# A change to a kernel

A Trainium2 kernel in raw Bass. Each change is traced through the code before it is run; then its result is given, and at the end why.

## The inputs

From the reference program:

~~~python
kernel_name = 'mk_recurrent_d2_jaxref_r8_0e49ab'
~~~

The reference program's inputs, by name, type and shape:

~~~text
L0_attn_x: float32 [4, 1024, 128]
L0_attn_w_attn: float32 [384, 128]
L0_attn_w_proj: float32 [128, 128]
L0_ffn_weight: float32 [128, 128]
L0_ffn_alpha: float32 [1]
L0_ffn_bias: float32 [128]
L1_attn_W_in: float32 [384, 128]
L1_attn_W_out: float32 [128, 128]
L1_ffn_router_w: float32 [8, 128]
L1_ffn_router_b: float32 [8]
L1_ffn_w1: float32 [8, 512, 128]
L1_ffn_b1: float32 [8, 512]
L1_ffn_w2: float32 [8, 128, 512]
L1_ffn_b2: float32 [8, 128]
L1_ffn_ln_w: float32 [128]
L1_ffn_ln_b: float32 [128]
~~~

## The kernel

This version passes the check below. Parts that the changes do not touch are left out, as marked.

~~~python
from contextlib import ExitStack
import concourse.bass as bass
import numpy as np
from concourse import mybir
F32 = mybir.dt.float32
F16 = mybir.dt.float16
BF16 = mybir.dt.bfloat16
ALU = mybir.AluOpType
ACT = mybir.ActivationFunctionType
AX = mybir.AxisListType
P = 128
B, T, C = 4, 1024, 128
NT = B * T // P
TAUS = T // P
H, D = 16, 8
W = 64
NG = 4
NPAIR = H // 2
VW = 32
EPS0 = 1e-5
IL = 4
NEG = -1e30
ORD = 5
SW = C + H
E, FF = 8, 512
# ... lines 26 to 30 left out
INV = float(D) ** -0.5
# ... lines 32 to 35 left out
PARTS = [(0, 0), (1, 0), (0, 1)]
SLOT = 512
BLK = SLOT // P
PASSES = (2 * B * T - E) // SLOT + E
LEAD = 4
# ... lines 41 to 47 stand in the diff
    def __init__(self, t, m):
        self.static = isinstance(t, int)
        if self.static:
            t, m = (4 * t + m) // 4, (4 * t + m) % 4
        self.t, self.m = t, m
        self.batch = m % 4
        self.tau = t + m // 4
        self.index = t * 4 + m
        self.exists = not self.static or 0 <= self.index < NT
        self.first = self.static and self.tau == 0
    def before(self, lag):
        return Tile(self.t, self.m - lag)
# ... lines 60 to 62 left out
    def __init__(self, sem, per=1):
        self.sem, self.per = sem, per
    def wait(self, engine, tile, k=None):
        if tile.static and tile.index < 0:
            return
        k = self.per if k is None else k
        if tile.static and tile.index >= NT:
            tile, k = Tile(TAUS - 1, 3), self.per
        engine.wait_ge(self.sem, tile.count(self.per, k))
# ... lines 72 to 81 left out
def after(engine, sem, value):
    if value > 0:
        engine.wait_ge(sem, value)
def turn(engine, sem):
    engine.sem_inc(sem, 1)
def program(nc, x, proj_w, ffn_w, alpha, bias0, out_w, rope, eye, win_max, win_exp, pair_sel,
            router_w, router_b, cheb_w, cheb_out_w, tri, descend, earlier, slot_tab, experts_w, b1, b2, ln_w, ln_b, out):
    ctx = ExitStack()
    with ctx:
        def sb(name, shape, dt=F32):
            return ctx.enter_context(nc.sbuf_tensor(name, shape, dt))
        def bank(name, shape, dt=F32):
            return ctx.enter_context(nc.psum_tensor(name, shape, dt))
        def sem(name):
            return ctx.enter_context(nc.semaphore(name))
        def stage(name, per=1):
            return Stage(sem(name), per)
        x_all = sb("x_all", [P, NT, C])
        xn1_all = sb("xn1_all", [P, NT, C])
        xn1t_all = sb("xn1t_all", [P, NT, P])
        logits = sb("logits", [P, NT, 8])
        alpha_sb = sb("alpha_sb", [P, 1])
        bias0_sb = sb("bias0_sb", [P, C])
        wo = sb("wo", [P, C])
        rope_sb = sb("rope_sb", [P, TAUS, 2 * D])
        eye_sb = sb("eye_sb", [P, P])
# ... lines 108 to 114 left out
        half_sb = sb("half_sb", [P, 1])
# ... lines 116 to 118 left out
        xn, xnt, xn1, xn1t = (early[:, 4 * P * i:4 * P * i + 4 * P].rearrange("p (b c) -> p b c", b=4) for i in range(4))
# ... lines 120 to 129 left out
        rot = sb("rot", [P, 2, 2, 2 * C])
        xs = sb("xs", [P, 4, 2 * H, 4, D], F16)
# ... lines 132 to 140 left out
        sg = sb("sg", [P, C])
        stats1 = sb("stats1", [P, 4, 6])
        mv1 = sb("mv1", [P, 4, 2])
        rstd1 = sb("rstd1", [P, 4, 2])
# ... lines 145 to 151 left out
        b2_sb = sb("b2_sb", [E, C])
        lnw_sb = sb("lnw_sb", [P, C])
        lnb_sb = sb("lnb_sb", [P, C])
# ... lines 155 to 172 left out
        rs = sb("rs", [P, 8, NT])
        cwt = sb("cwt", [E, 2, B, P])
# ... lines 175 to 178 left out
        pr = sb("pr", [P, ORD, SW])
        nd, oc, oct_ = yts[:, 0:SW], yn, ynt
        dn = sb("dn", [P, 2, H])
# ... lines 182 to 188 stand in the diff
        q_ps = bank("q_ps", [P, 2 * NG, P], F16)
        t_ps = bank("t_ps", [P, 4, P])
        y_ps = bank("y_ps", [P, 4, P])
# ... lines 192 to 198 stand in the diff
        xin = xin.rearrange("p (i k c) -> p i k c", i=2, k=BLK)
        xg16 = xg16.rearrange("p (i s t) -> p i s t", i=2, s=2)
        ysb = vd[:, :, :, :, :].rearrange("p a b i w -> p (a b i w)")[:, FB * B * P:FB * B * P + 2 * BLK * C].rearrange("p (i k c) -> p i k c", i=2, k=BLK)
        s1_all = xn1t_all
        hid = [pexp[:, :, :, :].rearrange("p j a b -> p (j a b)"),
               vd[:, :, :, :, :].rearrange("p a b i w -> p (a b i w)")[:, 0:FB * B * P]]
        hid = [a.bitcast(F16).rearrange("p (s f t) -> p s f t", s=2, f=FB) for a in hid]
# ... lines 206 to 213 stand in the diff
        cc_ps = [y_ps[:, :, :].rearrange("p a b -> p (a b)"), q_ps[:, :, :].rearrange("p a b -> p (a b)").bitcast(F32)]
        o_ps = p_ps[:, 3 * C:4 * C]
        xt_ps = t_ps[:, :, :].rearrange("p a b -> p (a b)").bitcast(F16)
        count_ps = y_ps[:, 2:4, :].rearrange("p a b -> p (a b)")
        xbuf = nc.dram_tensor("xbuf", (BLOCKS * SLOT, 2 * C), F16, kind="Internal").ap()
        ybuf = nc.dram_tensor("ybuf", (BLOCKS * SLOT, C), F32, kind="Internal").ap()
# ... lines 220 to 233 left out
        s_gathered = [sem(f"s_gathered{n}") for n in range(TAUS)]
# ... lines 235 to 245 left out
        s_turn_pool, s_turn_dve = sem("s_turn_pool"), sem("s_turn_dve")
        xn_transposed = stage("xn_transposed")
        projected = stage("projected")
        qk_transposed = stage("qk_transposed")
# ... lines 250 to 253 left out
        y_transposed = stage("y_transposed")
        yn_transposed = stage("yn_transposed")
        out_projected = stage("out_projected")
        xn1_transposed = stage("xn1_transposed")
        routed = stage("routed")
        xnt_copied = stage("xnt_copied")
        high_ready = stage("high_ready")
# ... lines 261 to 266 left out
        xn1t_copied = stage("xn1t_copied")
# ... lines 268 to 271 left out
        rotated = stage("rotated", 6)
        gate_in_ready = stage("gate_in_ready")
        y_normed = stage("y_normed", 2)
        gate_steps = stage("gate_steps", 8)
        xn1_ready = stage("xn1_ready")
        logits_ready = stage("logits_ready")
        rstd_ready = stage("rstd_ready", 2)
        parts_doubled = stage("parts_doubled", 2)
        values_kept = stage("values_kept")
        rstd1_ready = stage("rstd1_ready", 2)
        xn1_stored = stage("xn1_stored", 4)
# ... lines 283 to 291 left out
        s_bias_summed = sem("s_bias_summed")
# ... lines 293 to 301 left out
        s_oc_copied = sem("s_oc_copied")
        s_s1_copied = sem("s_s1_copied")
        s_cw_copied = sem("s_cw_copied")
# ... lines 305 to 311 stand in the diff
        s_gate = sem("s_gate")
        s_result = sem("s_result")
        s_low = sem("s_low")
        s_rstd2 = sem("s_rstd2")
        block = ctx.enter_context(nc.Block())
        @block.sync
        def _(sp):
            xv = x.rearrange("b (t p) c -> p t b c", p=P)
            xo = x_all[:, :, :].rearrange("p (t b) c -> p t b c", b=B)
            weights = [(wp[:, 0:3 * C], proj_w), (wraw[:, :], ffn_w), (alpha_sb[:, :], alpha), (bias0_sb[:, :], bias0),
                       (wo[:, :], out_w), (rope_sb[:, :, :], rope), (eye_sb[:, :], eye), (rw[:, :], router_w),
# ... lines 323 to 337 left out
            for buf, sem_, zeros in ((xbuf, s_zeroed, zero_sb[:, :]), (ybuf, s_y_zeroed, zero_sb[:, :].bitcast(F32))):
# ... lines 339 to 384 left out
            for n in range(TAUS):
                sp.wait_ge(s_result, n + 1)
                sp.dma_start(out.rearrange("b (t p) c -> p t b c", p=P)[:, n, :, :], res[n % 2]).then_inc(s_out[n % 2], 16)
            sp.wait_ge(s_out[0], 16 * TAUS // 2)
            sp.wait_ge(s_out[1], 16 * TAUS // 2)
        @block.gpsimd
        def _(pool):
# ... lines 392 to 399 left out
            def send(rows):
                for i in range(sent[0], sent[0] + rows):
# ... lines 402 to 404 left out
                            pool.wait_ge(s_slots, g + 1)
                    pool.wait_ge(xn1_stored.sem, 4 * (n + 1))
# ... lines 407 to 413 stand in the diff
                    nc.gpsimd.tensor_copy(xn1_all[:, l4.index, :].rearrange("p (a b) -> p a b", b=IL), xn1[:, l4.batch, :].rearrange("p (b a) -> p a b", b=IL)).then_inc(xn1_stored.sem, 1)
                    turn(pool, s_turn_pool)
                    nc.gpsimd.tensor_copy(x16[:, l4.index, 0:C].rearrange("p (a b) -> p a b", b=IL), xn1[:, l4.batch, :].rearrange("p (b a) -> p a b", b=IL)).then_inc(xn1_stored.sem, 1)
# ... lines 417 to 422 stand in the diff
                    turn(pool, s_turn_pool)
                    nc.gpsimd.tensor_copy(vd[:, n.batch, 0, :, :], vd[:, n.batch, 2, :, :]).then_inc(values_kept.sem, 1)
                    send(first)
                    high_ready.wait(pool, n)
                    qk_transposed.wait(pool, n.before(4))
                    turn(pool, s_turn_pool)
                    nc.gpsimd.tensor_copy(xs[:, n.batch, 0:H, 2, :], xs[:, n.batch, 0:H, 0, :]).then_inc(parts_doubled.sem, 1)
                    turn(pool, s_turn_pool)
                    nc.gpsimd.tensor_copy(xs[:, n.batch, H:2 * H, 1, :], xs[:, n.batch, H:2 * H, 0, :]).then_inc(parts_doubled.sem, 1)
                if head.exists:
                    stats_ready.wait(pool, head)
                    turn(pool, s_turn_pool)
# ... lines 435 to 444 stand in the diff
                    blocks = bass.ds(l3.index * 2, 2)
                    weights_split.wait(pool, l3.before(1))
                    turn(pool, s_turn_pool)
                    nc.gpsimd.tensor_copy(split_sb[:, :, 0, :], experts_sb[:, blocks, :]).then_inc(weights_split.sem, 1)
                    weights_split.wait(pool, l3, 1)
                    turn(pool, s_turn_pool)
                    nc.gpsimd.tensor_tensor(split_sb[:, :, 1, :], experts_sb[:, blocks, :], split_sb[:, :, 0, :], ALU.subtract).then_inc(weights_split.sem, 1)
                    weights_split.wait(pool, l3, 2)
# ... lines 453 to 479 stand in the diff
                for k in range(4):
                    step(Tile(t, k))
# ... lines 482 to 484 left out
            step(Tile(TAUS, 0), 2, 1)
            step(Tile(TAUS, 1), 0, 1)
            step(Tile(TAUS, 2))
            step(Tile(TAUS, 3))
            send(10)
            step(Tile(TAUS, 4))
            send(6)
            step(Tile(TAUS, 5))
            send(2 * NT - sent[0])
            for i in range(PASSES):
# ... lines 495 to 506 stand in the diff
                n, l2, l3, l4 = (head.before(i) for i in (1, 3, 4, 6))
                def exponentials(j):
                    scored.wait(act, l2, j + 1)
                    weighted.wait(act, l2.before(1), j + 1)
                    nc.scalar.activation(pexp[:, j, :, :], e_ps[j % 2][:, :, :], ACT.Exp,
                                         scale=float(D) ** -0.5).then_inc(exp_ready.sem, 1)
                if l3.exists:
                    gate_in_ready.wait(act, l3)
                    gate_steps.wait(act, l3.before(1), 1)
                    nc.scalar.activation(ez[:, :], z[:, l3.batch, :], ACT.Tanh, scale=0.5).then_inc(gate_exp_ready.sem, 1)
# ... lines 517 to 539 stand in the diff
                        for a in range(2):
# ... lines 541 to 546 stand in the diff
                    yn_transposed.wait(act, l3)
                    out_projected.wait(act, l3.before(1))
                    nc.scalar.copy(ynt[:, :], t_ps[:, 3, :]).then_inc(ynt_copied.sem, 1)
                if l2.exists:
                    exponentials(3)
                if n.exists:
                    scored.wait(act, n.before(4))
                    qk_copied.wait(act, n.before(4))
                    nc.scalar.copy(kt[:, n.batch, :, 0:W], kt[:, n.batch, :, P:W + P]).then_inc(qk_copied.sem, 1) if not n.first else \
                        nc.scalar.copy(kt[:, n.batch, :, 0:W], kt[:, n.batch, :, 0:W]).then_inc(qk_copied.sem, 1)
                    qk_transposed.wait(act, n)
                    nc.scalar.copy(qt[:, n.batch, :, :], q_ps[:, 0:NG, :]).then_inc(qk_copied.sem, 1)
                    qk_copied.wait(act, n, 1)
                    nc.scalar.copy(kt[:, n.batch, :, W:W + P], q_ps[:, NG:2 * NG, :]).then_inc(qk_copied.sem, 1)
                if l2.exists:
                    weighted.wait(act, l2)
                    y_transposed.wait(act, l2.before(1))
                    nc.scalar.copy(yts[:, :], y_ps[:, 0:2, :].rearrange("p a b -> p (a b)")).then_inc(yt_copied.sem, 1)
# ... lines 565 to 569 left out
            nc.scalar.mul(w_in[:, 0:2 * C], w_in[:, 0:2 * C], INV * R1).then_inc(s_scaled, 1)
            act.wait_ge(s_chosen, 3)
            nc.scalar.activation(rs[:, 5, :], rs[:, 4, :], ACT.Exp).then_inc(s_route_exp, 1)
            act.wait_ge(s_late_weights, 16 * 9)
            weighted.wait(act, Tile(TAUS, 0))
            values_kept.wait(act, Tile(TAUS, 0))
# ... lines 576 to 621 left out
            def y_copy(i):
# ... lines 623 to 626 left out
                nc.scalar.copy(ysb[:, i % 2, :, :], d_ps[i % 2]).then_inc(s_y_copied, 1)
# ... lines 628 to 650 left out
                    rows_copy(i + 2)
            oc_copy(NT - 1)
# ... lines 653 to 667 stand in the diff
            pe.wait_ge(s_cleared, 1)
            nc.tensor.matmul(t_ps[:, 0, 0:1], ones_sb[:, :], wsum[:, 0:1], start=True, stop=True).then_inc(s_abs_summed, 1)
# ... lines 670 to 672 left out
            def count(g):
# ... lines 674 to 676 left out
                yt_copied.wait(pe, Tile(5, 0) if g == 0 else Tile(TAUS - 1, 3))
# ... lines 678 to 680 left out
                for k in range(1, n + 1):
                    last = nc.tensor.matmul(count_ps[:, k * E:(n + 1) * E], onesb_sb[:, :], columns[:, 0:(n + 1 - k) * E],
                                            start=False, stop=k == n)
                last.then_inc(s_counted, 1)
                counted[0] = g + 1
            def window(n, j):
                c = j // 2
                ps = m_ps[j % 2]
                maxima_ready.wait(pe, n.before(1), 3 + j) if j < 2 else maxima_ready.wait(pe, n, j - 1)
# ... lines 690 to 692 left out
            def max_scores(n, j):
# ... lines 694 to 697 left out
                for g in range(NG):
                    for a in range(2):
                        r = 32 * (2 * jp + a)
                        last = nc.tensor.matmul(ps[W * a:W * a + W, g, lo:P],
# ... lines 702 to 715 left out
            def scores(n, j):
                jp, gg = j // 2, j % 2
                ps = e_ps[j % 2]
                for i in range(2):
                    g = 2 * gg + i
                    for a in range(2):
# ... lines 722 to 727 left out
                        last = nc.tensor.matmul(o[:, P + W:2 * P], k[:, 2 * W:3 * W], q[:, W:P], start=False, stop=True, skip_group_check=True)
                last.then_inc(scored.sem, 1)
            def weigh(n, j):
# ... lines 731 to 734 left out
                yt_copied.wait(pe, n.before(1))
                for part in range(3):
                    for i in range(2):
# ... lines 738 to 746 left out
                        else:
                            last = nc.tensor.matmul(o[:, W:P], v[:, 2, :], w[:, P + W:2 * P], start=False, stop=True, skip_group_check=True)
                last.then_inc(weighted.sem, 1)
            def step(head):
                n, l1, l2, l3, l4 = (head.before(i) for i in (1, 2, 3, 4, 6))
                if l1.exists:
                    window(l1, 0)
                    window(l1, 1)
                if l2.exists:
                    offsets(l2, 0)
                if l1.exists:
                    max_scores(l1, 0)
                    max_scores(l1, 1)
                if l2.exists:
                    scores(l2, 0)
                logits_ready.wait(pe, l4.before(1))
# ... lines 763 to 768 stand in the diff
                if l2.exists:
                    offsets(l2, 1)
                    scores(l2, 1)
                    weigh(l2, 0)
                if n.exists:
                    xnt_copied.wait(pe, n)
# ... lines 775 to 783 stand in the diff
                    nc.tensor.transpose(t_ps[:, 3, :], yts[:, P:2 * P], eye_sb[:, :]).then_inc(y_transposed.sem, 1)
                if l1.exists:
                    window(l1, 2)
                    window(l1, 3)
                if l2.exists:
                    offsets(l2, 2)
                if l1.exists:
                    max_scores(l1, 2)
                    max_scores(l1, 3)
                if l2.exists:
# ... lines 794 to 800 stand in the diff
                if n.exists:
                    rotated.wait(pe, n)
                    parts_doubled.wait(pe, n)
                    high_ready.wait(pe, n)
                    qk_copied.wait(pe, l1)
                    if n.static and n.index == 0:
                        pe.wait_ge(s_masks, 16 * 9)
                    for i in range(2 * NG):
                        last = nc.tensor.transpose(q_ps[:, i, :], xs[:, n.batch, 4 * i:4 * i + 4, :, :].rearrange("p h s d -> p (h s d)"),
                                                   eye16_sb[:, :])
                    last.then_inc(qk_transposed.sem, 1)
                if l4.exists:
                    xnt_copied.wait(pe, n)
                    xn1t_copied.wait(pe, l4)
                    ynt_copied.wait(pe, l3)
                    nc.tensor.matmul(t_ps[:, 1, 0:8], xn1t[:, l4.batch, :], rw[:, :], start=True, stop=True).then_inc(routed.sem, 1)
                if l3.exists:
                    ynt_copied.wait(pe, l3)
                    rotated.wait(pe, n, 3)
                    values_placed.wait(pe, n)
                    gate_in_ready.wait(pe, n)
                    nc.tensor.matmul(p_ps[:, 0:C], ynt[:, :], wo[:, :], start=True, stop=True).then_inc(out_projected.sem, 1)
                if l2.exists:
                    scores(l2, 3)
                if l1.exists:
                    maxima_ready.wait(pe, l1)
                    ynt_copied.wait(pe, l3)
                    for c in range(2):
                        last = nc.tensor.transpose(tb_ps[0:NPAIR, c * P:c * P + P], mneg[:, l1.batch, c, :], eyeb_sb[:, :])
# ... lines 830 to 870 left out
            def transpose_rows(i):
# ... lines 872 to 875 left out
                for part in range(2):
                    for k in range(BLK):
                        at = part * SLOT + k * P
                        last = nc.tensor.transpose(xt_ps[:, at:at + P], xin[:, i % 2, k, part * C:part * C + C], eye16_sb[:, :])
                last.then_inc(s_rows_transposed, 1)
            def up(i, f):
# ... lines 882 to 887 left out
                for k, (a, b) in enumerate(PARTS):
                    last = nc.tensor.matmul(u_ps[f % 2], wb1[:, i % 2, f, a, :], xg16[:, i % 2, b, :], start=k == 0, stop=k == len(PARTS) - 1)
                last.then_inc(s_hidden, 1)
            def down(i, b):
# ... lines 892 to 896 left out
                for f in range(FB):
                    for k, (w, x) in enumerate(PARTS):
                        last = nc.tensor.matmul(d_ps[i % 2][:, b, :], hid[i % 2][:, x, f, b * P:b * P + P], wb2[:, i % 2, f, w, :],
# ... lines 900 to 929 left out
            def bias_terms(n):
                after(pe, s_cw_copied, n - 1)
                for b in range(B):
# ... lines 933 to 946 stand in the diff
            nc.vector.memset(half_sb[:, :], -0.5)
            nc.vector.memset(onesb_sb[:, :], 1.0)
# ... lines 949 to 952 left out
            nc.vector.memset(xs[:, :, :, 3, :], 0.0)
# ... lines 954 to 961 left out
            nc.vector.tensor_reduce(wsum[:, 0:1], wraw[:, :], AX.X, ALU.add, apply_absolute_value=True).then_inc(s_ternary_steps, 1)
            dve.wait_ge(s_abs_summed, 1)
            nc.vector.tensor_scalar(wsum[:, 1:2], t_ps[:, 0, 0:1], 1.0 / (C * C), 0.7, ALU.mult, ALU.mult).then_inc(s_ternary_steps, 1)
            dve.wait_ge(s_ternary_steps, 2)
            nc.vector.tensor_scalar(wneg[:, :], wraw[:, :], -1.0, wsum[:, 1:2], ALU.mult, ALU.is_gt).then_inc(s_ternary_steps, 1)
            dve.wait_ge(s_ternary_steps, 3)
            nc.vector.scalar_tensor_tensor(wneg[:, :], wraw[:, :], wsum[:, 1:2], wneg[:, :], ALU.is_gt, ALU.subtract).then_inc(s_ternary_steps, 1)
            dve.wait_ge(s_ternary_steps, 4)
            nc.vector.tensor_scalar(wp[:, 3 * C:4 * C], wneg[:, :], alpha_sb[:, 0:1], None, ALU.mult).then_inc(s_ternary_steps, 1)
            def maxima(n, j):
                max_scored.wait(dve, n, j + 1)
                max_transposed.wait(dve, n.before(4))
# ... lines 974 to 987 stand in the diff
                    turn(dve, s_turn_dve)
                    nc.vector.bn_stats(stats[:, head.batch, :], x_all[:, head.index, :]).then_inc(stats_ready.sem, 1)
                    stats_ready.wait(dve, head, 1)
# ... lines 991 to 1005 stand in the diff
                    qk = p_ps[:, 0:2 * C].rearrange("p (h e f) -> p h e f", e=2, f=D // 2)
                    ra = rot[:, r, 0, :].rearrange("p (h d) -> p h d", d=D)
                    rbt = rot[:, r, 1, :].rearrange("p (h e f) -> p h e f", e=2, f=D // 2)
                    cos = rope_sb[:, n.tau, 0:D].unsqueeze(1).to_broadcast([P, 2 * H, D])
                    high_ready.wait(dve, n.before(2))
                    nc.vector.tensor_tensor(ra, p_ps[:, 0:2 * C].rearrange("p (h d) -> p h d", d=D), cos, ALU.mult).then_inc(rotated.sem, 1)
# ... lines 1012 to 1024 stand in the diff
                    y_normed.wait(dve, l3, 1)
                    nc.vector.tensor_tensor(yn[:, :].rearrange("p (i a d) -> p i a d", a=2, d=D), yv[:, :, :, 0:8],
                                            rden[:, :].rearrange("p (i a) -> p i a", a=2).unsqueeze(3).to_broadcast([P, NPAIR, 2, D]),
                                            ALU.mult).then_inc(y_normed.sem, 1)
                if l1.exists:
                    maxima(l1, 2)
                if n.exists:
                    high_ready.wait(dve, n)
                    rv = rot[:, r, 0, :].rearrange("p (h d) -> p h d", d=D)
                    nc.vector.tensor_tensor(xs[:, n.batch, 0:H, 1, :], rv[:, 0:H, :], xs[:, n.batch, 0:H, 0, :], ALU.subtract).then_inc(rotated.sem, 1)
                    nc.vector.tensor_tensor(xs[:, n.batch, H:2 * H, 2, :], rv[:, H:2 * H, :], xs[:, n.batch, H:2 * H, 0, :], ALU.subtract).then_inc(rotated.sem, 1)
                if l3.exists:
                    gate_exp_ready.wait(dve, l3)
                    nc.vector.scalar_tensor_tensor(gd[:, :], ez[:, :], 1.0, z[:, l3.batch, :], ALU.add, ALU.mult).then_inc(gate_steps.sem, 1)
                if l1.exists:
                    maxima(l1, 3)
                if l3.exists:
                    out_projected.wait(dve, l3)
                    gate_steps.wait(dve, l3, 1)
                    nc.vector.scalar_tensor_tensor(sg[:, :], p_ps[:, 0:C], 0.5, gd[:, :], ALU.mult, ALU.mult).then_inc(gate_steps.sem, 1)
                    gate_steps.wait(dve, l3, 2)
                    nc.vector.tensor_tensor(x_all[:, l3.index, :], x_all[:, l3.index, :], sg[:, :], ALU.add).then_inc(gate_steps.sem, 1)
                    gate_steps.wait(dve, l3, 3)
                    turn(dve, s_turn_dve)
                    nc.vector.bn_stats(stats1[:, l3.batch, :], x_all[:, l3.index, :]).then_inc(gate_steps.sem, 1)
                if l1.exists:
                    max_transposed.wait(dve, l1)
                    scored.wait(dve, l1.before(4))
# ... lines 1053 to 1055 left out
                    for a in range(2):
                        nc.vector.tensor_copy(mm_sb[W + 32 * a:W + 32 * a + NPAIR, l1.batch, :].rearrange("p (r c q) -> p r c q", r=2, c=2),
                                              mt[:, a, :, :].unsqueeze(1).to_broadcast([NPAIR, 2, 2, W])).then_inc(maxima_placed.sem, 1)
                if head.exists:
                    rstd_ready.wait(dve, head)
                    xn_transposed.wait(dve, head.before(4))
                    nc.vector.tensor_scalar(xn[:, head.batch, :], x_all[:, head.index, :], mv[:, head.batch, 0:1], rstd[:, head.batch, 1:2],
                                            ALU.subtract, ALU.mult).then_inc(xn_ready.sem, 1)
                if l4.exists:
                    routed.wait(dve, l4)
                    max_transposed.wait(dve, l1)
                    nc.vector.tensor_tensor(logits[:, l4.index, :], t_ps[:, 1, 0:8], rb[:, :], ALU.add).then_inc(logits_ready.sem, 1)
                if l3.exists:
# ... lines 1069 to 1074 stand in the diff
                ins.then_inc(s_route_steps, 1)
                dve.wait_ge(s_route_steps, route[0])
            def wide(ap, n=NT):
                return ap.unsqueeze(2).to_broadcast([P, n, E])
            def choose(g):
# ... lines 1080 to 1095 left out
                nc.vector.tensor_tensor(ms[:, g, 0:n, :], rt[:, 0, lo:hi, :], rt[:, 1, lo:hi, :], ALU.add).then_inc(s_chosen, 1)
# ... lines 1097 to 1112 left out
            def owners():
# ... lines 1114 to 1127 left out
                nc.vector.tensor_tensor(owner[:, 1, :], rk[0:1, PASSES:2 * PASSES], passes, ALU.add).then_inc(s_owner, 1)
            for n in range(8):
                step(Tile(0, n))
            dve.wait_ge(s_x[2], 16 * (TAUS - 2))
# ... lines 1132 to 1151 left out
            def weights_of_two():
                dve.wait_ge(s_route_exp, 1)
                link(nc.vector.tensor_scalar(rs[:, 6, :], rs[:, 5, :], 1.0, None, ALU.add))
                link(nc.vector.reciprocal(rs[:, 7, :], rs[:, 6, :]))
                link(nc.vector.tensor_tensor(rs[:, 6, :], rs[:, 5, :], rs[:, 7, :], ALU.mult))
# ... lines 1157 to 1163 stand in the diff
                nc.vector.tensor_scalar(t[:, 0, :, 0:C], p_ps[:, 0:2 * C].rearrange("p (a c) -> p a c", a=2), R1 * CLIP, -R1 * CLIP,
                                        ALU.min, ALU.max).then_inc(s_clipped, 1)
            def cheb_keys(c):
                at = [keys_steps(c)]
                def done(ins, wait=True):
                    at[0] += 1
                    ins.then_inc(s_keys, 1)
                    if wait:
                        dve.wait_ge(s_keys, at[0])
# ... lines 1173 to 1186 left out
            def cheb_out(c):
                at = [CHEB2 * c]
                def done(ins, wait=True):
                    at[0] += 1
                    ins.then_inc(s_outs, 1)
                    if wait:
                        dve.wait_ge(s_outs, at[0])
# ... lines 1194 to 1204 left out
                done(nc.vector.tensor_tensor(oc[:, :].rearrange("p (h d) -> p h d", d=D), nd[:, 0:C].rearrange("p (h d) -> p h d", d=D),
                                             dn[:, 1, :].unsqueeze(2).to_broadcast([P, H, D]), ALU.mult))
# ... lines 1207 to 1210 left out
            for c in range(NT):
                if c + 1 < NT:
                    cheb_keys(c + 1)
                if c + 2 < NT:
                    clip(c + 2)
# ... lines 1216 to 1264 stand in the diff
    inv = (1.0 / np.float32(10000.0) ** (np.arange(0, D, 2, dtype=np.float32) / np.float32(D))).astype(np.float32)
    ang = np.outer(np.arange(T, dtype=np.float32), inv).astype(np.float32)
    cos, sin = np.cos(ang), np.sin(ang)
    rope = np.concatenate([cos, cos, sin, -sin], 1).astype(np.float32).reshape(TAUS, P, 2 * D).transpose(1, 0, 2)
    q, k = np.arange(W)[:, None], np.arange(W)[None, :]
    before, own = np.where(k >= q, 0, NEG), np.where(k <= q, 0, NEG)
    win_max = np.tile(np.concatenate([before, own], 1)[:, None, :], (2, NG, 1))
    win_exp = np.concatenate([own.T, before.T, before.T, own.T], 1)
# ... lines 1273 to 1322 left out
~~~

## The check

Each version is built for the chip and then run in the instruction-level simulator with its race detector on. The run must end, and the outputs must be finite and agree with the reference within bounds. A version can fail by a data race, a semaphore race, a deadlock, NaN or inf, wrong values, a read of memory that it has not written, or a refusal by the build. The simulator fills memory that was never written with NaN and refuses most reads of bytes that still belong to an earlier tile. The race detector takes semaphore waits and drains, with what follows from them, as order. Queue order serves between TensorE's matmuls and transposes, except in the row-tile case below; on another engine it does not order a compute instruction's write after an earlier compute instruction's read, whatever the distance. It also counts as data races, when nothing orders them, two engines on one PSUM bank and 32-partition quadrant, reads included; two matmuls from different row tiles of one tiling mode into one bank and quadrant; and two Pool instructions in which different Q7 cores both read or both write the same 16 partitions, the cores being counted from each operand's start partition. A wait on an engine's compute instruction covers its earlier compute instructions. Most reads of SBUF or PSUM bytes last written under another tensor's name are refused, padding included.

## Change 1, to the kernel above

~~~diff
--- before.py
+++ after.py
@@ -41,7 +41,7 @@
 GROUPS = [(0, 14), (14, 28), (28, 32)]
 REGION = B * T
 BLOCKS = PASSES - 1 + E * E - 2 * B * T // SLOT + 1
-GATE = 5
+GATE = 4
 assert LEAD + PASSES < NT
 TCOLS = 2 * E * E + PASSES
 class Tile:
@@ -182,7 +182,6 @@
         stats2 = sb("stats2", [P, B, 6])
         mv2 = sb("mv2", [P, 2, B, 2])
         rstd2 = sb("rstd2", [P, 2, 2, B])
-        eps2_sb = sb("eps2_sb", [P, B])
         m_ps = [bank(f"m_ps{i}", [P, NG, P]) for i in range(2)]
         e_ps = [bank(f"e_ps{i}", [P, 2, 2 * P]) for i in range(2)]
         p_ps = bank("p_ps", [P, 4 * C])
@@ -192,7 +191,7 @@
         tb_ps = t_ps[:, :, :].rearrange("p a b -> p (a b)").bitcast(BF16)
         carry = early[0:1, 0:B * ORD * SW].rearrange("p (b w) -> p b w", b=B)
         last_sb = early[:, 0:2 * ORD * SW].rearrange("p (b w) -> p b w", b=2)
-        y2, e2, res0, acc0 = (xs[:, i, :, :, :].rearrange("p h s d -> p (h s d)").bitcast(F32).rearrange("p (b c) -> p b c", b=B)
+        y2, e2, res0, y3 = (xs[:, i, :, :, :].rearrange("p h s d -> p (h s d)").bitcast(F32).rearrange("p (b c) -> p b c", b=B)
                               for i in range(4))
         cheb = early1[:, :].rearrange("p (m j w) -> p j m w", m=5, j=ORD)
         xin, xg16 = (xs[:, 2 * i:2 * i + 2, :, :, :].rearrange("p b h s d -> p (b h s d)") for i in range(2))
@@ -206,8 +205,8 @@
         gel = [rot[:, i, :, :].rearrange("p a b -> p (a b)") for i in range(2)] + \
               [qt[:, 2 * i:2 * i + 2, :, :].rearrange("p b g t -> p (b g t)").bitcast(F32) for i in range(2)]
         w16 = experts_sb[:, :, :].bitcast(F16).rearrange("p k (s c) -> p k s c", s=2)
-        res1, acc1 = (gel[i].rearrange("p (b c) -> p b c", b=B) for i in range(2))
-        res, acc = [res0, res1], [acc0, acc1]
+        res1 = gel[0].rearrange("p (b c) -> p b c", b=B)
+        res, y2 = [res0, res1], [y2, y3]
         yg = experts_sb
         u_ps = [m_ps[i][:, :, :].rearrange("p a b -> p (a b)") for i in range(2)]
         d_ps = [e_ps[i][:, :, :].rearrange("p a (h b) -> p (a h) b", b=P) for i in range(2)]
@@ -305,7 +304,8 @@
         s_tanh = sem("s_tanh")
         s_keys = sem("s_keys")
         s_outs = sem("s_outs")
-        s_biased = sem("s_biased")
+        s_weighed = sem("s_weighed")
+        s_normed2 = sem("s_normed2")
         s_mixed = sem("s_mixed")
         s_stats2 = sem("s_stats2")
         s_spread = sem("s_spread")
@@ -407,7 +407,7 @@
                     nc.gpsimd.indirect_dma_start(xbuf, bass.IndirectOffsetOnAxis(ap=slots[:, k, n:n + 1], axis=0), x16[:, n, :], None).then_inc(s_scattered, 16)
                 sent[0] += rows
             def step(head, first=0, second=0):
-                n, l3, l5, l4 = (head.before(i) for i in (1, 4, 5, 6))
+                n, l3, l4 = (head.before(i) for i in (1, 4, 6))
                 if l4.exists:
                     xn1_ready.wait(pool, l4)
                     turn(pool, s_turn_pool)
@@ -417,6 +417,9 @@
                     xn1_stored.wait(pool, l4, 2)
                     turn(pool, s_turn_pool)
                     nc.gpsimd.tensor_tensor(x16[:, l4.index, C:2 * C], xn1_all[:, l4.index, :], x16[:, l4.index, 0:C], ALU.subtract).then_inc(xn1_stored.sem, 1)
+                    xn1t_copied.wait(pool, l4)
+                    turn(pool, s_turn_pool)
+                    nc.gpsimd.tensor_copy(xn1t_all[:, l4.index, :], xn1t[:, l4.batch, :]).then_inc(xn1_stored.sem, 1)
                 if n.exists:
                     weighted.wait(pool, n.before(4))
                     values_placed.wait(pool, n.before(4))
@@ -435,10 +438,6 @@
                     nc.gpsimd.tensor_scalar(rstd[:, head.batch, 0:1], mv[:, head.batch, 1:2], EPS0, None, ALU.add).then_inc(rstd_ready.sem, 1)
                     rstd_ready.wait(pool, head, 1)
                     nc.gpsimd.tensor_tensor(rstd[:, head.batch, 1:2], rstd[:, head.batch, 0:1], half_sb[:, 0:1], ALU.pow).then_inc(rstd_ready.sem, 1)
-                if l4.exists:
-                    xn1t_copied.wait(pool, l4)
-                    turn(pool, s_turn_pool)
-                    nc.gpsimd.tensor_copy(xn1t_all[:, l4.index, :], xn1t[:, l4.batch, :]).then_inc(xn1_stored.sem, 1)
                 if l3.exists:
                     if l3.static and l3.index == 0:
                         pool.wait_ge(s_experts, 16 * E)
@@ -453,27 +452,24 @@
                     turn(pool, s_turn_pool)
                     nc.gpsimd.tensor_copy(w16[:, blocks, :, :], split_sb[:, :, :, :]).then_inc(weights_split.sem, 1)
                     send(second)
-                if l5.exists:
-                    gate_steps.wait(pool, l5, 8)
+                    gate_steps.wait(pool, l3, 8)
                     turn(pool, s_turn_pool)
-                    nc.gpsimd.tensor_scalar(rstd1[:, l5.batch, 0:1], mv1[:, l5.batch, 1:2], 1.0 / C, EPS0, ALU.mult, ALU.add).then_inc(rstd1_ready.sem, 1)
-                    rstd1_ready.wait(pool, l5, 1)
-                    nc.gpsimd.tensor_tensor(rstd1[:, l5.batch, 1:2], rstd1[:, l5.batch, 0:1], half_sb[:, 0:1], ALU.pow).then_inc(rstd1_ready.sem, 1)
+                    nc.gpsimd.tensor_scalar(rstd1[:, l3.batch, 0:1], mv1[:, l3.batch, 1:2], 1.0 / C, EPS0, ALU.mult, ALU.add).then_inc(rstd1_ready.sem, 1)
+                    rstd1_ready.wait(pool, l3, 1)
+                    nc.gpsimd.tensor_tensor(rstd1[:, l3.batch, 1:2], rstd1[:, l3.batch, 0:1], half_sb[:, 0:1], ALU.pow).then_inc(rstd1_ready.sem, 1)
             def low_parts(i):
                 for f in range(FB):
                     pool.wait_ge(s_gelu, 2 * (FB * i + f) + 2)
                     after(pool, s_pass_done, i - 1)
                     nc.gpsimd.tensor_tensor(hid[i % 2][:, 1, f, :], gel[f], hid[i % 2][:, 0, f, :], ALU.subtract).then_inc(s_low, 1)
             def gather(n):
-                for b in range(B):
-                    for k in range(2):
-                        nc.gpsimd.indirect_dma_start(yg[:, 2 * (B * n + b) + k, :], None, ybuf,
+                for k in range(2):
+                    for b in range(B):
+                        nc.gpsimd.indirect_dma_start(yg[:, (2 * n + k) * B + b, :], None, ybuf,
                                                      bass.IndirectOffsetOnAxis(ap=slots[:, k, B * n + b:B * n + b + 1], axis=0)).then_inc(s_gathered[n], 16)
-            def deviation(n):
-                pool.wait_ge(s_spread, B * (n + 1))
-                nc.gpsimd.tensor_tensor(rstd2[:, n % 2, 0, :], mv2[:, n % 2, :, 1], eps2_sb[:, :], ALU.add).then_inc(s_rstd2, 1)
-                pool.wait_ge(s_rstd2, 2 * n + 1)
-                nc.gpsimd.tensor_tensor(rstd2[:, n % 2, 1, :], rstd2[:, n % 2, 0, :], half_sb[:, 0:1].to_broadcast([P, B]), ALU.pow).then_inc(s_rstd2, 1)
+            def inverse_root(n):
+                pool.wait_ge(s_rstd2, 3 * n + 1)
+                nc.gpsimd.tensor_tensor(rstd2[:, n % 2, 0, :], rstd2[:, n % 2, 0, :], half_sb[:, 0:1].to_broadcast([P, B]), ALU.pow).then_inc(s_rstd2, 1)
             for n in range(8):
                 step(Tile(0, n))
             with pool.Fori(2, 6) as t:
@@ -495,12 +491,12 @@
                 low_parts(i)
             pool.wait_ge(s_rows_out[0], 16 * ((PASSES + 1) // 2))
             pool.wait_ge(s_rows_out[1], 16 * (PASSES // 2))
-            for n in range(5):
-                gather(n)
+            gather(0)
+            gather(1)
             for n in range(TAUS):
-                deviation(n)
-                if n + 5 < TAUS:
-                    gather(n + 5)
+                if n + 2 < TAUS:
+                    gather(n + 2)
+                inverse_root(n)
         @block.scalar
         def _(act):
             def step(head):
@@ -517,23 +513,17 @@
                 if l2.exists:
                     exponentials(0)
                 xn_transposed.wait(act, n)
+                if l4.exists:
+                    xn1_transposed.wait(act, l4)
+                    routed.wait(act, l4.before(2))
+                    xn1_stored.wait(act, l4.before(2))
+                    nc.scalar.copy(xn1t[:, l4.batch, :], t_ps[:, 0, :]).then_inc(xn1t_copied.sem, 1)
                 if n.exists:
                     projected.wait(act, n.before(4))
                     nc.scalar.copy(xnt[:, n.batch, :], t_ps[:, 1, :]).then_inc(xnt_copied.sem, 1)
                 if l2.exists:
                     exponentials(1)
-                if l4.exists:
-                    xn1_transposed.wait(act, l4)
-                    y_transposed.wait(act, l3)
-                    routed.wait(act, l4.before(2))
-                    xn1_stored.wait(act, l4.before(2))
-                    nc.scalar.copy(xn1t[:, l4.batch, :], t_ps[:, 0, :]).then_inc(xn1t_copied.sem, 1)
                 if n.exists:
-                    rotated.wait(act, n, 4)
-                    qk_transposed.wait(act, n.before(4))
-                    parts_doubled.wait(act, n.before(4))
-                    nc.scalar.copy(xs[:, n.batch, :, 0, :],
-                                   rot[:, n.batch % 2, 0, :].rearrange("p (h d) -> p h d", d=D)).then_inc(high_ready.sem, 1)
                     gate_in_ready.wait(act, n)
                     values_kept.wait(act, n)
                     for blk in range(2):
@@ -541,6 +531,11 @@
                             src = p_ps[W * blk:W * blk + W, 2 * C:3 * C].rearrange("p (i a d) -> p i a d", a=2, d=D)
                             nc.scalar.copy(vd[W * a:W * a + W, n.batch, 1 + blk, :, 9 * a:9 * a + D],
                                            src[:, :, a, :]).then_inc(values_placed.sem, 1)
+                    rotated.wait(act, n, 4)
+                    qk_transposed.wait(act, n.before(4))
+                    parts_doubled.wait(act, n.before(4))
+                    nc.scalar.copy(xs[:, n.batch, :, 0, :],
+                                   rot[:, n.batch % 2, 0, :].rearrange("p (h d) -> p h d", d=D)).then_inc(high_ready.sem, 1)
                 if l2.exists:
                     exponentials(2)
                 if l3.exists:
@@ -653,15 +648,37 @@
             s1_copy(NT - 1)
             def cw_copy(n):
                 act.wait_ge(s_cw_transposed, n + 1)
-                after(act, s_bias_summed, n - 1)
+                after(act, s_mixed, n - 1)
                 nc.scalar.copy(cwt[:, n % 2, :, :], m_ps[n % 2][0:E, :, :]).then_inc(s_cw_copied, 1)
+            def weigh_rows(n):
+                act.wait_ge(s_gathered[n], 16 * 2 * B)
+                for k in range(2):
+                    for b in range(B):
+                        t = B * n + b
+                        last = nc.scalar.mul(yg[:, (2 * n + k) * B + b, :], yg[:, (2 * n + k) * B + b, :], rs[:, 7 - k, t:t + 1])
+                    last.then_inc(s_weighed, 1)
+            def normalise(n):
+                act.wait_ge(s_rstd2, 3 * n + 3)
+                after(act, s_result, n - 1)
+                for b in range(B):
+                    last = nc.scalar.activation(y2[n % 2][:, b, :], d_ps[n % 2][:, b, :], ACT.Identity,
+                                                scale=rstd2[:, n % 2, 0, b:b + 1], bias=rstd2[:, n % 2, 1, b:b + 1])
+                last.then_inc(s_normed2, 1)
+            def tangent(n):
+                act.wait_ge(s_gate, GATE * n + 2)
+                nc.scalar.activation(e2, y2[n % 2], ACT.Tanh, scale=0.5).then_inc(s_tanh, 1)
             cw_copy(0)
             cw_copy(1)
+            weigh_rows(0)
             for n in range(TAUS):
-                act.wait_ge(s_gate, GATE * n + 3)
-                nc.scalar.activation(e2, y2, ACT.Tanh, scale=0.5).then_inc(s_tanh, 1)
+                normalise(n)
+                if n:
+                    tangent(n - 1)
                 if n + 2 < TAUS:
                     cw_copy(n + 2)
+                if n + 1 < TAUS:
+                    weigh_rows(n + 1)
+            tangent(TAUS - 1)
         @block.tensor
         def _(pe):
             pe.wait_ge(s_ternary_steps, 1)
@@ -763,6 +780,9 @@
                 maxima_placed.wait(pe, l1.before(1))
                 if head.static:
                     ynt_copied.wait(pe, l3.before(1))
+                if l4.exists:
+                    xn1_ready.wait(pe, l4)
+                    nc.tensor.transpose(t_ps[:, 0, :], xn1[:, l4.batch, :], eye_sb[:, :]).then_inc(xn1_transposed.sem, 1)
                 if n.exists:
                     xn_ready.wait(pe, n)
                     nc.tensor.transpose(t_ps[:, 1, :], xn[:, n.batch, :], eye_sb[:, :]).then_inc(xn_transposed.sem, 1)
@@ -775,9 +795,7 @@
                     gate_steps.wait(pe, l3.before(1), 2)
                     nc.tensor.matmul(p_ps[:, :], xnt[:, n.batch, :], wp[:, :], start=True, stop=True).then_inc(projected.sem, 1)
                 xnt_copied.wait(pe, n)
-                if l4.exists:
-                    xn1_ready.wait(pe, l4)
-                    nc.tensor.transpose(t_ps[:, 0, :], xn1[:, l4.batch, :], eye_sb[:, :]).then_inc(xn1_transposed.sem, 1)
+                xn1t_copied.wait(pe, l4)
                 if l3.exists:
                     yt_copied.wait(pe, l3)
                     nc.tensor.transpose(t_ps[:, 2, :], yts[:, 0:P], eye_sb[:, :])
@@ -794,7 +812,6 @@
                     scores(l2, 2)
                     weigh(l2, 1)
                     offsets(l2, 3)
-                xn1t_copied.wait(pe, l4)
                 if l3.exists:
                     y_normed.wait(pe, l3)
                     nc.tensor.transpose(t_ps[:, 3, :], yn[:, :], eye_sb[:, :]).then_inc(yn_transposed.sem, 1)
@@ -933,14 +950,23 @@
                     last = nc.tensor.transpose(m_ps[n % 2][0:E, b, :], cw[:, B * n + b, :], eye_sb[:, :])
                 last.then_inc(s_cw_transposed, 1)
                 pe.wait_ge(s_cw_copied, n + 1)
-                after(pe, s_biased, n - 1)
+                after(pe, s_normed2, n - 1)
                 for b in range(B):
-                    last = nc.tensor.matmul(d_ps[n % 2][:, b, :], cwt[:, n % 2, b, :], b2_sb[:, :], start=True, stop=True)
-                last.then_inc(s_bias_summed, 1)
+                    nc.tensor.matmul(d_ps[n % 2][:, b, :], cwt[:, n % 2, b, :], b2_sb[:, :], start=b == 0, stop=False, skip_group_check=True)
+                nc.tensor.matmul(d_ps[n % 2], eye_sb[:, :], xn1_all[:, B * n:B * n + B, :], start=False, stop=False, skip_group_check=True)
+            def mix(n):
+                for k in range(2):
+                    pe.wait_ge(s_weighed, 2 * n + k + 1)
+                    last = nc.tensor.matmul(d_ps[n % 2], eye_sb[:, :], yg[:, (2 * n + k) * B:(2 * n + k) * B + B, :], start=False, stop=k == 1,
+                                            skip_group_check=True)
+                last.then_inc(s_mixed, 1)
             pe.wait_ge(s_gelu, 2 * FB * PASSES)
             pe.wait_ge(s_y_copied, PASSES)
+            bias_terms(0)
             for n in range(TAUS):
-                bias_terms(n)
+                if n + 1 < TAUS:
+                    bias_terms(n + 1)
+                mix(n)
         @block.vector
         def _(dve):
             nc.vector.memset(ones_sb[:, :], 1.0)
@@ -974,14 +1000,14 @@
                 nc.vector.tensor_reduce(mneg[:, n.batch, j // 2, (j % 2) * NG:(j % 2) * NG + NG], m_ps[j % 2][:, :, :],
                                         AX.X, ALU.max, negate=True).then_inc(maxima_ready.sem, 1)
             def step(head):
-                n, l1, l3, l5, l4 = (head.before(i) for i in (1, 2, 4, 5, 6))
-                if l1.exists:
-                    maxima(l1, 0)
-                    maxima(l1, 1)
+                n, l1, l3, l4 = (head.before(i) for i in (1, 2, 4, 6))
                 if l4.exists:
                     rstd1_ready.wait(dve, l4)
                     nc.vector.tensor_scalar(xn1[:, l4.batch, :], xn1[:, l4.batch, :], rstd1[:, l4.batch, 1:2], None,
                                             ALU.mult).then_inc(xn1_ready.sem, 1)
+                if l1.exists:
+                    maxima(l1, 0)
+                    maxima(l1, 1)
                 if head.exists:
                     if head.static and head.batch == 0 and head.tau < 2:
                         dve.wait_ge(s_x[head.tau], 16)
@@ -991,15 +1017,6 @@
                     rstd_ready.wait(dve, head.before(4), 1)
                     turn(dve, s_turn_dve)
                     nc.vector.bn_aggr(mv[:, head.batch, :], stats[:, head.batch, :]).then_inc(stats_ready.sem, 1)
-                if l5.exists:
-                    gate_steps.wait(dve, l5, 5)
-                    xn1_stored.wait(dve, l5.before(4))
-                    xn1_transposed.wait(dve, l5.before(4))
-                    nc.vector.tensor_scalar(xn1[:, l5.batch, :].rearrange("p (b a) -> p a b", b=IL), x_all[:, l5.index, :].rearrange("p (a b) -> p a b", b=IL), mv1[:, l5.batch, 0:1], None, ALU.subtract).then_inc(gate_steps.sem, 1)
-                    gate_steps.wait(dve, l5, 6)
-                    nc.vector.tensor_tensor(sg[:, :], xn1[:, l5.batch, :], xn1[:, l5.batch, :], ALU.mult).then_inc(gate_steps.sem, 1)
-                    gate_steps.wait(dve, l5, 7)
-                    nc.vector.tensor_reduce(mv1[:, l5.batch, 1:2], sg[:, :], AX.X, ALU.add).then_inc(gate_steps.sem, 1)
                 if n.exists:
                     projected.wait(dve, n)
                     r = n.batch % 2
@@ -1012,13 +1029,12 @@
                     for e in range(2):
                         sin = rope_sb[:, n.tau, D + 4 * e:D + 4 * e + 4].unsqueeze(1).to_broadcast([P, 2 * H, D // 2])
                         nc.vector.tensor_tensor(rbt[:, :, e, :], qk[:, :, 1 - e, :], sin, ALU.mult).then_inc(rotated.sem, 1)
+                    gate_steps.wait(dve, n.before(4), 1)
+                    nc.vector.tensor_tensor(z[:, n.batch, :], p_ps[:, 3 * C:4 * C], bias0_sb[:, :], ALU.add).then_inc(gate_in_ready.sem, 1)
                     rotated.wait(dve, n, 3)
                     nc.vector.tensor_tensor(rot[:, r, 0, :], rot[:, r, 0, :], rot[:, r, 1, :], ALU.add).then_inc(rotated.sem, 1)
-                    gate_steps.wait(dve, n.before(4), 1)
-                    nc.vector.tensor_tensor(z[:, n.batch, :], p_ps[:, 3 * C:4 * C], bias0_sb[:, :], ALU.add).then_inc(gate_in_ready.sem, 1)
                 if l3.exists:
                     y_transposed.wait(dve, l3)
-                    xn1t_copied.wait(dve, l4)
                     yn_transposed.wait(dve, l3.before(1))
                     yv = t_ps[:, 2:4, :].rearrange("p j (g w) -> p (j g) w", w=VW)[:, :, 0:18].rearrange("p i (a e) -> p i a e", a=2)
                     nc.vector.reciprocal(rden[:, :].rearrange("p (i a) -> p i a", a=2), yv[:, :, :, 8]).then_inc(y_normed.sem, 1)
@@ -1069,6 +1085,14 @@
                     gate_steps.wait(dve, l3, 4)
                     turn(dve, s_turn_dve)
                     nc.vector.bn_aggr(mv1[:, l3.batch, :], stats1[:, l3.batch, :]).then_inc(gate_steps.sem, 1)
+                    gate_steps.wait(dve, l3, 5)
+                    xn1_stored.wait(dve, l3.before(4))
+                    xn1_transposed.wait(dve, l3.before(4))
+                    nc.vector.tensor_scalar(xn1[:, l3.batch, :].rearrange("p (b a) -> p a b", b=IL), x_all[:, l3.index, :].rearrange("p (a b) -> p a b", b=IL), mv1[:, l3.batch, 0:1], None, ALU.subtract).then_inc(gate_steps.sem, 1)
+                    gate_steps.wait(dve, l3, 6)
+                    nc.vector.tensor_tensor(sg[:, :], xn1[:, l3.batch, :], xn1[:, l3.batch, :], ALU.mult).then_inc(gate_steps.sem, 1)
+                    gate_steps.wait(dve, l3, 7)
+                    nc.vector.tensor_reduce(mv1[:, l3.batch, 1:2], sg[:, :], AX.X, ALU.add).then_inc(gate_steps.sem, 1)
             route = [0]
             def link(ins):
                 route[0] += 1
@@ -1157,7 +1181,6 @@
                 link(nc.vector.tensor_tensor(rt[:, 0, :, :], rt[:, 0, :, :], wide(rs[:, 7, :]), ALU.mult))
                 link(nc.vector.tensor_tensor(rt[:, 1, :, :], rt[:, 1, :, :], wide(rs[:, 6, :]), ALU.mult))
                 link(nc.vector.tensor_tensor(cw[:, :, :], rt[:, 0, :, :], rt[:, 1, :, :], ALU.add))
-                link(nc.vector.memset(eps2_sb[:, :], 1e-12))
             def clip(c):
                 dve.wait_ge(s_v_copied, c + 1)
                 t = cheb[:, :, c % 3:4 + c % 2:3 + c % 2 - c % 3, :]
@@ -1216,49 +1239,43 @@
                 cheb_out(c)
                 if c == 0:
                     weights_of_two()
-            def combine(n):
-                a, m = acc[n % 2], mv2[:, n % 2, :, :]
-                dve.wait_ge(s_bias_summed, n + 1)
-                nc.vector.tensor_tensor(a, xn1_all[:, B * n:B * n + B, :], d_ps[n % 2], ALU.add).then_inc(s_biased, 1)
-                dve.wait_ge(s_biased, n + 1)
-                dve.wait_ge(s_gathered[n], 16 * 2 * B)
-                for k in range(2):
-                    for b in range(B):
-                        t = B * n + b
-                        if k:
-                            dve.wait_ge(s_mixed, 2 * B * n + b + 1)
-                        nc.vector.scalar_tensor_tensor(a[:, b, :], yg[:, 2 * t + k, :], rs[:, 7 - k, t:t + 1], a[:, b, :],
-                                                       ALU.mult, ALU.add).then_inc(s_mixed, 1)
+            def spread(n):
+                m = mv2[:, n % 2, :, :]
+                dve.wait_ge(s_mixed, n + 1)
                 for b in range(B):
-                    dve.wait_ge(s_mixed, 2 * B * n + B + b + 1)
-                    nc.vector.bn_stats(stats2[:, b, :], a[:, b, :]).then_inc(s_stats2, 1)
+                    nc.vector.bn_stats(stats2[:, b, :], d_ps[n % 2][:, b, :]).then_inc(s_stats2, 1)
                 for b in range(B):
                     dve.wait_ge(s_stats2, B * n + b + 1)
                     nc.vector.bn_aggr(m[:, b, :], stats2[:, b, :]).then_inc(s_spread, 1)
+                dve.wait_ge(s_spread, B * (n + 1))
+                after(dve, s_normed2, n - 1)
+                nc.vector.tensor_scalar(rstd2[:, n % 2, 0, :], m[:, :, 1], 1e-12, None, ALU.add).then_inc(s_rstd2, 1)
+            def offset(n):
+                dve.wait_ge(s_rstd2, 3 * n + 2)
+                nc.vector.scalar_tensor_tensor(rstd2[:, n % 2, 1, :], mv2[:, n % 2, :, 0], -1.0, rstd2[:, n % 2, 0, :],
+                                               ALU.mult, ALU.mult).then_inc(s_rstd2, 1)
             def gate(n):
                 at = [GATE * n]
                 def done(ins):
                     at[0] += 1
                     ins.then_inc(s_gate, 1)
                     dve.wait_ge(s_gate, at[0])
-                a, m, r = acc[n % 2], mv2[:, n % 2, :, :], res[n % 2]
-                dve.wait_ge(s_rstd2, 2 * n + 2)
-                for b in range(B):
-                    last = nc.vector.tensor_scalar(y2[:, b, :], a[:, b, :], m[:, b, 0:1], rstd2[:, n % 2, 1, b:b + 1], ALU.subtract, ALU.mult)
-                done(last)
-                done(nc.vector.tensor_tensor(y2[:, :, :], y2[:, :, :], lnw_sb[:, :].unsqueeze(1).to_broadcast([P, B, C]), ALU.mult))
-                done(nc.vector.tensor_tensor(y2[:, :, :], y2[:, :, :], lnb_sb[:, :].unsqueeze(1).to_broadcast([P, B, C]), ALU.add))
+                y, r = y2[n % 2], res[n % 2]
+                dve.wait_ge(s_normed2, n + 1)
+                done(nc.vector.tensor_tensor(y, y, lnw_sb[:, :].unsqueeze(1).to_broadcast([P, B, C]), ALU.mult))
+                done(nc.vector.tensor_tensor(y, y, lnb_sb[:, :].unsqueeze(1).to_broadcast([P, B, C]), ALU.add))
                 after(dve, s_out[n % 2], 16 * (n // 2))
-                done(nc.vector.tensor_tensor(r, y2[:, :, :], s1_all[:, B * n:B * n + B, :], ALU.mult))
+                done(nc.vector.tensor_tensor(r, y, s1_all[:, B * n:B * n + B, :], ALU.mult))
                 dve.wait_ge(s_tanh, n + 1)
                 done(nc.vector.scalar_tensor_tensor(r, e2[:, :, :], 1.0, r, ALU.add, ALU.mult))
                 nc.vector.tensor_tensor(r, r, x_all[:, B * n:B * n + B, :], ALU.add).then_inc(s_result, 1)
                 assert at[0] == GATE * (n + 1)
             dve.wait_ge(s_s1_copied, NT)
             for n in range(TAUS):
-                combine(n)
+                spread(n)
                 if n:
                     gate(n - 1)
+                offset(n)
             gate(TAUS - 1)
 def constants():
     import numpy as np
~~~

### Trace

1. Hunks in order.
 - `GATE` goes from 5 to 4. `eps2_sb` goes.
 - Views: `acc0` becomes `y3` (`xs[:, 3]`), `acc1` goes, and `y2` becomes the pair `[y2, y3]`.
 - Semaphores: `s_biased` is replaced by `s_weighed` and `s_normed2`.
 - Pool step: the `xn1t_all` copy moves up into the l4 block, and the `rstd1` pair runs on l3 instead of l5.
 - Pool tail: `gather` uses index `(2n+k)*B+b`; `deviation` becomes `inverse_root`; gathers run two ahead.
 - ACT step: the `xn1t` copy moves before `xnt`, and `values_placed` before `high_ready`.
 - ACT tail: new `weigh_rows`, `normalise` and `tangent`; `cw_copy` waits `s_mixed`.
 - PE step: the xn1 transpose (`t_ps[:, 0]`) moves before the xn transpose, and the `xn1t_copied` wait moves up.
 - PE tail: `bias_terms` accumulates in `d_ps`, with a new `mix`.
 - DVE step: xn1 scaling comes first, `z` precedes the fourth `rotated`, and the l5 block joins l3.
 - DVE tail: `combine` becomes `spread` and `offset`; `gate` is shortened.

2. PSUM bank of `t_ps` in the step. DVE lost `xn1t_copied.wait(dve, l4)` and ACT lost `y_transposed.wait(act, l3)`. Can ACT's read of `t_ps[:, 0, :]` meet PE's y transposes or DVE's read of `t_ps[:, 2:4, :]`? PE now executes `xnt_copied.wait(pe, n)` and `xn1t_copied.wait(pe, l4)` before those transposes, and DVE waits `y_transposed`. ACT reads only after `xn_transposed.wait(act, n)`, which covers the earlier xn1 transpose, plus `xn1_transposed`. Closed by the moved PE wait. The previous step's readers of the bank are covered by `logits_ready`, `maxima_placed`, and the `ynt_copied` and `y_normed` waits PE has already passed.

3. `p_ps` and the reordered `z`. ACT reads `p_ps[.., 2*C:3*C]` after `gate_in_ready`. DVE issues the three `rotated` products before `z`, and a wait on `z` covers earlier DVE instructions. The fourth `rotated` reads only SBUF and has its own `rotated.wait(dve, n, 3)`. ACT's later `rotated.wait(act, n, 4)` needs nothing that ACT still owes. Closed.

4. The l5 to l3 move. At head 4 DVE finishes `gate_steps` 8 for tile 0, and Pool then writes `rstd1` for it at the end of its step. DVE asks for it at head 6 (l4 = 0), two steps later. At the last, l3 = 31 is at head 35 and l4 = 31 at head 37. Reuse of `xn1` for tile 4 at head 8 waits `xn1_stored` and `xn1_transposed` of tile 0, both served at head 6. The per-tile totals stay 8, 4 and 2. Pool's `xn1t_copied.wait(pool, l4)` before the n block needs ACT's early copy, which needs PE's early transpose, which needs DVE's first instruction of the step. There is no backward edge to Pool's n block. Closed.

5. Accumulation in `d_ps`. The first bias matmul has `start=b == 0`. The Trainium skill's PSUM page says `first_mm` clears the written bits of the whole 2 KiB bank on the written quadrants. Columns of b = 1..3 are then overwritten, and the eye matmul of 512 columns adds everywhere. Two `mix` matmuls add the weighed rows. Reuse of the bank two tiles later waits `s_normed2`, whose producer depends on DVE's statistics of the bank. The values equal the old sums. Closed.

6. `yg` indices. Blocks run to (2*7+1)*4+3 = 63, the same 64 blocks as before. `weigh_rows(n)` waits `16 * 2 * B` = 128 on its own semaphore, the total of eight gathers. `rs[:, 7 - k]` is written by DVE in `weights_of_two` at c = 0. ACT has already executed `oc_copy(NT - 1)`; its wait is left out, but it copies the last `cheb_out` result. Nothing printed speaks against order there.

7. Tail counts, first trip.
 - PE: `bias_terms(0)`, then `bias_terms(1)`, which needs `s_cw_copied` 2. ACT does `cw_copy(0)`, `cw_copy(1)` and `weigh_rows(0)` without needing later work.
 - `mix(0)` takes `s_weighed` 1 and 2, and raises `s_mixed` to 1.
 - DVE `spread(0)` raises `s_rstd2` to 1. Pool `inverse_root(0)` waits 1 and raises it to 2. DVE `offset(0)` waits 2 and raises it to 3.
 - ACT `normalise(0)` waits 3 and raises `s_normed2` to 1. With n = 0 there is no `tangent`. ACT goes on to `cw_copy(2)` and `weigh_rows(1)`.

8. Second trip.
 - PE `bias_terms(2)` gets `s_cw_copied` 3 and `s_normed2` 1. `mix(1)` gets `s_weighed` 3 and 4, so `s_mixed` is 2.
 - DVE `spread(1)` raises `s_rstd2` to 4, and Pool `inverse_root(1)` raises it to 5.
 - DVE's next item is `gate(n - 1)`, that is `gate(0)`, and only afterwards `offset(1)`.
 - `gate(0)` waits `s_normed2` 1 (met), does its three products, raising `s_gate` to 3, then stops at `dve.wait_ge(s_tanh, n + 1)`, value 1.

9. Who raises `s_tanh` to 1? The printed increment is in `tangent(0)`. ACT's loop is `normalise(n)` followed by `if n: tangent(n - 1)`, so `tangent(0)` stands behind `normalise(1)`. `normalise(1)` begins with `act.wait_ge(s_rstd2, 3 * n + 3)`, value 6. The sixth increment belongs to `offset(1)`, which on DVE stands behind `gate(0)`.

10. Can another increment break the cycle? Pool's next increment of `s_rstd2` is `inverse_root(2)`, which waits 7. `spread(2)` is behind `offset(1)` on DVE. So `s_rstd2` stays at 5. An increment of `s_tanh` in left-out lines would have let the old `gate(0)` wait pass before its tanh; the old wait `n + 1` pairs exactly with one increment per tile. The cycle DVE `s_tanh` 1 → ACT `s_rstd2` 6 → DVE `offset(1)` stands on every schedule.

11. Remaining places. `gate` has four `done` calls, so `GATE` = 4 agrees with its assert, and `tangent` at `GATE * n + 2` follows the two products. `y2[n % 2]` is rewritten after `s_result` n - 1. These close. The scalar and bias operands of the new ACT instructions are `[P, 1]` pointers, which the Trainium skill's ScalarE page allows.

12. Weighing. No earlier race or refusal appeared in the printed lines. The cycle at the second tail tile is independent of timing: ACT cannot leave `normalise(1)` and DVE cannot leave `gate(0)`. The forecast is a deadlock after one normalised tile, before the first result is stored.

Verdict before the run: it deadlocks (chance of passing: 3 in 100).

### Result

The version deadlocked.

~~~text
DeadlockException: Deadlock detected!
simulate(): machine quiescent with 22 timeline(s) still parked — deadlock:
  core 0 I-11932: parked on SemWait { wait: SyncWait { sync_type: semaphore, id: 202, ant_name: Some("s_cw_copied"), wait_mode: sem_ge_imm, wait_value: Some(4), wait_reg: None }, receive_overhead_ns: 12 }
  core 0 I-15152: parked on SemWait { wait: SyncWait { sync_type: semaphore, id: 203, ant_name: Some("s_tanh"), wait_mode: sem_ge_imm, wait_value: Some(1), wait_reg: None }, receive_overhead_ns: 7 }
  core 0 I-2147: parked on SemWait { wait: SyncWait { sync_type: semaphore, id: 212, ant_name: Some("s_result"), wait_mode: sem_ge_imm, wait_value: Some(1), wait_reg: None }, receive_overhead_ns: 0 }
  core 0 I-3859: parked on SemWait { wait: SyncWait { sync_type: semaphore, id: 214, ant_name: Some("s_rstd2"), wait_mode: sem_ge_imm, wait_value: Some(7), wait_reg: None }, receive_overhead_ns: 35 }
[cut]
~~~

## Trying a fix

Steps 9 and 10 found this cycle. The DVE park on `s_tanh` 1 is `gate(0)`; Pool's `s_rstd2` 7 is `inverse_root(2)`; PE's `s_cw_copied` 4 awaits `cw_copy(3)` behind ACT's `normalise(1)`. ACT must issue `tangent(n - 1)` first, which keeps DVE's order `spread`, `gate`, `offset`.

~~~diff
--- before.py
+++ after.py
@@ -672,7 +672,7 @@
             weigh_rows(0)
             for n in range(TAUS):
-                normalise(n)
                 if n:
                     tangent(n - 1)
+                normalise(n)
                 if n + 2 < TAUS:
                     cw_copy(n + 2)
~~~

`tangent(0)` needs only `s_gate` 2, from `gate(0)`, which follows `spread(1)`. That statistic needs `mix(1)`, whose `s_weighed` and `s_cw_copied` counts ACT raised in its previous trip. `gate(0)` then ends, `offset(1)` raises `s_rstd2` to 6 and `normalise(1)` runs. Counts and buffer waits are unchanged. The remaining risk is a race or a wrong value in the later tail tiles that the deadlock hid, or in left-out lines; none is apparent. Chance of passing: 84 in 100.

The patched version passed the check.

The run confirms that the swap cures the cycle; the patched version was not run on a chip. "ACT must issue `tangent(n - 1)` first" is too strong: by the printed waits, placing `offset(n)` before `gate(n - 1)` on DVE would also break the cycle, though no run tested that. The patch adds no wait. It gives up no overlap of `normalise(n)` with `gate(n - 1)` either, since `normalise(n)` needs `offset(n)`, which stands behind `gate(n - 1)` on DVE.

## Why change 1 failed

Two in-order streams that signal each other must not each put a wait for the other ahead of the increment that the other needs before it can meet that wait. The rule comes from the code. Before the change, DVE normalised inside `gate`, Pool's `deviation` needed only `s_spread` from another engine, and before its tanh of a tile ACT waited on nothing that stood behind DVE's tanh wait for that tile. A chip would hang too (not run): the Trainium skill's page on debugging hangs names unsatisfiable semaphore waits as a cause.

The trace in hindsight. The forecast was right, by the true cause. Steps 8 to 10 decided it, and their counts agree with the code.

Step 8 is false in "does its three products": before the tanh wait `gate(0)` does two multiplications and one addition. `s_gate` does reach 3.

Step 11 is false in "follows the two products": `GATE * n + 2` follows one multiplication and one addition.

Step 6 partly rested on left-out lines for `oc_copy`, and step 10 argued about left-out increments of `s_tanh`. The parked wait for 1 settles that none came. The patched version keeps the code of steps 2 to 7, so their doubts are settled for this check.

To carry over. When one tail loop is split over two engines that signal each other, write out each engine's order for the second trip and check that the two do not each wait for the other ahead of the increment that the other needs first.
